# A change to a kernel

A Trainium2 kernel in raw Bass. Each change is traced through the code before it is run; then its result is given, and at the end why.

## The inputs

From the reference program:

~~~python
kernel_name = 'mk_gnn_preln_d4_gnn_r32_743ca8'
~~~

The reference program's inputs, by name, type and shape:

~~~text
x: float32 [625, 512]
src: int32 [20000]
dst: int32 [20000]
edge_type_10: int32 [20000]
edge_weight: float32 [20000]
node_vec1: float32 [625, 1]
L0_gnn_W1: float32 [512, 512]
L0_gnn_b1: float32 [512]
L0_gnn_W2: float32 [512, 512]
L0_gnn_b2: float32 [512]
L1_gnn_W1: float32 [512, 64]
L1_gnn_b1: float32 [64]
L1_gnn_W2: float32 [64, 512]
L1_gnn_b2: float32 [512]
L2_gnn_f_w1: float32 [64, 16]
L2_gnn_f_b1: float32 [16]
L2_gnn_f_w2: float32 [16, 16]
L2_gnn_f_b2: float32 [16]
L2_gnn_s1_w: float32 [4, 16, 512]
L2_gnn_s1_b: float32 [4, 512]
L2_gnn_b1_w: float32 [4, 16, 512]
L2_gnn_b1_b: float32 [4, 512]
L2_gnn_wq: float32 [4, 512, 512]
L2_gnn_bq: float32 [4, 512]
L2_gnn_wk: float32 [4, 512, 512]
L2_gnn_bk: float32 [4, 512]
L2_gnn_wv: float32 [4, 512, 512]
L2_gnn_bv: float32 [4, 512]
L2_gnn_wo: float32 [4, 512, 512]
L2_gnn_bo: float32 [4, 512]
L2_gnn_s2_w: float32 [4, 16, 512]
L2_gnn_s2_b: float32 [4, 512]
L2_gnn_b2_w: float32 [4, 16, 512]
L2_gnn_b2_b: float32 [4, 512]
L2_gnn_m_w1: float32 [4, 512, 512]
L2_gnn_m_b1: float32 [4, 512]
L2_gnn_m_w2: float32 [4, 512, 512]
L2_gnn_m_b2: float32 [4, 512]
L3_gnn_Wq: float32 [2, 512, 512]
L3_gnn_bq: float32 [2, 512]
L3_gnn_Wk: float32 [2, 512, 512]
L3_gnn_bk: float32 [2, 512]
L3_gnn_Wv: float32 [2, 512, 512]
L3_gnn_bv: float32 [2, 512]
L3_gnn_Ws: float32 [2, 512, 512]
L3_gnn_bs: float32 [2, 512]
L3_gnn_W1: float32 [512, 1024]
L3_gnn_b1: float32 [1024]
L3_gnn_W2: float32 [1024, 512]
L3_gnn_b2: float32 [512]
L3_gnn_ln_g: float32 [512]
L3_gnn_ln_b: float32 [512]
~~~

## The kernel

This version passes the check below. Parts that the changes do not touch are left out, as marked.

~~~python
from contextlib import ExitStack
import concourse.bass as bass
import numpy as np
from concourse import mybir
FP32, F32R = mybir.dt.float32, mybir.dt.float32r
BF16, FP16, I32 = mybir.dt.bfloat16, mybir.dt.float16, mybir.dt.int32
ALU = mybir.AluOpType
ACT = mybir.ActivationFunctionType
N, D, E = 625, 512, 20000
TILES, R = 5, 125
C = D // 128
H2 = 314
W = 2 * H2
# ... lines 14 to 17 left out
BLOCKS, HEADS2 = 4, 4
# ... lines 19 to 28 left out
PACK = 4096.0
# ... lines 30 to 32 left out
        self.filled, self.drained, counts = ring
        self.at = {n: (i % SLOTS, i // SLOTS) for i, n in enumerate(names)}
        assert len(self.at) == len(names)
        self.before = list(counts)
# ... lines 37 to 41 left out
    def wait_filled(self, eng, name, it=0):
# ... lines 43 to 45 left out
    def wait_drained(self, eng, name, it=0):
        eng.wait_ge(self.drained[self.at[name][0]], self.count(name, it) + 1)
    def acquire(self, eng, name, it=0):
# ... lines 49 to 52 left out
class Steps:
    def __init__(self, sem, per_body=0):
        self.sem, self.per_body, self.n, self.it = sem, per_body, 0, 0
    def body(self, it):
        assert isinstance(it, int) and it == 0 or self.n in (0, self.per_body), (self.sem, self.n)
        self.it, self.n = it, 0
    def done(self, ins):
        ins.then_inc(self.sem, 1)
        self.n += 1
    def wait(self, eng):
        eng.wait_ge(self.sem, self.it * self.per_body + self.n)
    def end(self):
        assert self.n == self.per_body, (self.n, self.per_body)
def halves(ap):
    return ap.rearrange("p (a b) -> p a b", a=2)
# ... lines 68 to 83 left out
def build(nc, a, out):
    sizes = dict(res=10240, mask=12576, w0=16384, w1=16384, w2=16384, yt=20480, qk=20096, v=20480,
                 p=12576, pt=25120, ot=20096, ws=8192, cond=2528, rows=6144, small=4096)
    origin, at = (nc.sbuf_base + 31) // 32 * 32, {}
    for name, size in sizes.items():
        at[name] = origin
# ... lines 90 to 103 left out
    def wide(s, p0=0, p1=128):
        return ps[s][p0:p1, :].rearrange("p (a b) -> p a b", a=2)[:, :, 0:H2]
    def blocks(s, n, p=128):
        return ps[s][0:p, 0:128 * n].rearrange("p (a b) -> p a b", a=n)[:, :, 0:R]
    res = sb("res", "res", [R, TILES, D])
    mask = sb("mask", "mask", [R, TILES, W])
    x = sb("x", "v", [R, TILES, D])
    x_spill = nc.dram_tensor("x_spill", [R, TILES, D], FP32, kind="Internal").ap()
# ... lines 112 to 117 left out
    rstd = small("rstd", [R, TILES])
    nmr = small("nmr", [R, TILES])
# ... lines 120 to 133 left out
    y1 = sb("y1", "p", [R, D], skip=2 * D * 4)
    y2 = sb("y2", "p", [R, 2, D], skip=3 * D * 4)
# ... lines 136 to 138 left out
    yt = pair("yt", "yt", [128, C, W])
# ... lines 140 to 146 left out
    cond = sb("cond", "cond", [128, W], F32R)
    ws_raw = sb("ws_raw", "ws", [128, 2, D])
    ws = sb("ws", "ws", [128, 2, D], F32R, 2 * D * 4)
    def sem(name):
        return nc.alloc_semaphore(name)
# ... lines 152 to 166 left out
    def pe_wide(pe, jobs, name, it, lhs, rhs, count, m=128, ready=None, parts=(0, 1)):
# ... lines 168 to 173 left out
    def pe_natural(pe, jobs, name, it, lhs, rhs, count, ready=None):
        s = jobs.acquire(pe, name, it)
        matmul3(pe, ps[s][0:R, 0:D], lhs, rhs, count, ready).then_inc(jobs.filled[s], 1)
    def pe_transposes(pe, jobs, name, it, source, count, rows_in, rows_out):
        s = jobs.acquire(pe, name, it)
        for b in range(count):
            ins = pe.transpose(ps[s][0:rows_out, 128 * b:128 * b + rows_in], source(b),
                               ident[0:rows_in, 0:rows_in])
        ins.then_inc(jobs.filled[s], 1)
    def t_slice(t):
        return slice(t * R, (t + 1) * R)
    def proj(weights, act):
        return (lambda c: (lambda i, kk: weights[i][:, kk, c * 128:(c + 1) * 128])), (lambda j, kk: act[j][:, kk, :])
    def split_weights(pool, steps, slot, split_sem, pieces=range(C), cols=D):
        for kk in pieces:
            own(pool)
            steps.done(pool.tensor_scalar(w[slot][0][:, kk, 0:cols], w_raw[slot][:, kk, 0:cols], 1.0, 1.0,
                                          ALU.mult, ALU.mult))
            steps.wait(pool)
            pool.tensor_tensor(w[slot][1][:, kk, 0:cols], w_raw[slot][:, kk, 0:cols],
                               w[slot][0][:, kk, 0:cols].bitcast(FP32), ALU.subtract).then_inc(split_sem, 1)
    def dve_stats(dve, steps, t, source, stats_done):
        steps.done(dve.bn_stats(stats[:, t, :], source))
        steps.wait(dve)
        own(dve)
        dve.bn_aggr(mv[:, t, :], stats[:, t, :]).then_inc(stats_done, 1)
    def pool_rstd(pool, steps, t, rstd_done):
        own(pool)
        steps.done(pool.tensor_scalar(rstd[:, t:t + 1], mv[:, t, 1:2], EPS, 1.0, ALU.add, ALU.mult))
        steps.wait(pool)
        steps.done(pool.tensor_tensor(rstd[:, t:t + 1], rstd[:, t:t + 1], neg_half[:, :], ALU.pow))
        steps.wait(pool)
        own(pool)
        pool.tensor_scalar(nmr[:, t:t + 1], mv[:, t, 0:1], rstd[:, t:t + 1], -1.0, ALU.mult,
                           ALU.mult).then_inc(rstd_done, 1)
    def act_hi(act, jobs, name, it, out_ap, in_ap, hi_done, bias=0.0):
        jobs.wait_filled(act, name, it)
        act.activation(out_ap, in_ap, ACT.Identity, bias=bias).then_inc(hi_done, 1)
# ... lines 212 to 268 left out
    def bank(n, cols=H2):
        return ps[n // 2][0:R, 512 * (n % 2):512 * (n % 2) + cols]
    s_ids, s_x, s_node, s_idf = sem("ids_loaded"), sem("x_loaded"), sem("node_made"), sem("ids_ready")
# ... lines 272 to 278 left out
    s_st, s_rs, s_hn, s_hh, s_hl = sem("a_stats"), sem("a_rstd"), sem("a_norm"), sem("a_hhi"), sem("a_hlo")
# ... lines 280 to 283 left out
    with nc.Block() as block:
# ... lines 285 to 299 left out
        def _(pool):
# ... lines 301 to 314 left out
            def add(c):
# ... lines 316 to 395 left out
        def _(act):
            act.wait_ge(s_x, 16)
            for t in range(TILES):
                act.wait_ge(s_rs, t + 1)
                act.activation(res[:, t, :], x[:, t, :], ACT.Relu, bias=nmr[:, t:t + 1],
                               scale=rstd[:, t:t + 1]).then_inc(s_hn, 1)
                act.wait_ge(s_hn, t + 1)
                act.activation(h_pair[0][:, t, :], res[:, t, :], ACT.Copy).then_inc(s_hh, 1)
            for c in range(CHUNKS):
                act.wait_ge(s_cf, c + 1)
                for m in range(TILES):
# ... lines 407 to 409 left out
                    act.activation(words[:, m, :], bank(n % 8), ACT.Copy).then_inc(s_words, 1)
                for m in range(TILES):
                    act.wait_ge(s_words, c * TILES + m + 1)
                    act.activation(quotient[:, m, :], words[:, m, :], ACT.Identity, bias=offset[:, 0:1],
                                   scale=1 / PACK).then_inc(s_quot, 1)
        @block.tensor
        def _(pe):
# ... lines 417 to 423 left out
            for c in range(CHUNKS):
# ... lines 425 to 434 left out
                pe.sem_inc(s_cf, 1)
# ... lines 436 to 450 left out
    gt = pair("gt", "rows", [128, W])
# ... lines 452 to 463 left out
    cond_hi = sb("cond_hi", "pt", [128, W], F32R, 7 * W * 4)
# ... lines 465 to 469 left out
    freq = sb("freq", "pt", [64, 1], FP32, CONST + W * 4 + 624)
    quarter = sb("quarter", "pt", [64, 1], FP32, CONST + W * 4 + 656)
    shift = sb("shift", "pt", [64, 1], FP32, CONST + W * 4 + 688)
# ... lines 473 to 479 stand in the diff
    jobs = Jobs(ring, names)
    s_hi, s_ai, s_relu, s_fd = sem("g_hi"), sem("g_ai_split"), sem("g_relu"), sem("g_f_split")
    s_row, s_xb, s_st, s_rs, s_hn = sem("g_rows"), sem("g_bias_added"), sem("g_stats"), sem("g_rstd"), sem("g_norm")
    s_pg, s_vg, s_w2, s_r, s_pad, s_w2z = (sem("g_pool_steps"), sem("g_dve_steps"), sem("g_w2_split"),
                                           sem("g_r_split"), sem("g_pads"), sem("g_w2_zeroed"))
    s_r1 = sem("g_b1row")
    s_in, s_k, s_fw, s_sp = sem("c_loaded"), sem("c_constants"), sem("c_f_w2_ready"), sem("spilled")
    s_max, s_ln, s_m = sem("c_clamped"), sem("c_logs"), sem("c_masks")
    s_ang, s_sin, s_ex, s_a1 = sem("c_angle"), sem("c_sin"), sem("c_exp"), sem("c_act1")
    s_c2, s_xs, s_wszero, s_wsz = sem("c_cond_hi"), sem("x_spilled"), sem("ws_zeroed"), sem("ws_constant_rows")
# ... lines 490 to 505 left out
    def split_ws(pool, steps):
# ... lines 507 to 513 left out
        pool.sem_inc(s_wss, 2)
    def load_row(sp, n, name, it):
        sp.dma_start(rows[n][:], block_of(name, it).to_broadcast([R, D])).then_inc(s_rows[n], 16)
    with nc.Block() as block:
        @block.sync
        def _(sp):
# ... lines 520 to 537 left out
            for quad in range(4):
                cols = slice(32 * quad, 32 * quad + COND)
                sp.dma_start(f_w2[0:COND, cols], a["L2_gnn_f_w2"]).then_inc(s_fw, 16)
                sp.dma_start(f_w2[COND:COND + 1, cols], a["L2_gnn_f_b2"].rearrange("(a n) -> a n", a=1)).then_inc(s_fw, 16)
                sp.dma_start(f_w2[COND:COND + 1, 32 * quad + COND:32 * quad + COND + 2],
                             act1[COND:COND + 1, 0:2]).then_inc(s_fw, 16)
# ... lines 544 to 555 left out
        def _(pool):
# ... lines 557 to 596 left out
            for t in range(TILES):
                pool.wait_ge(s_st, t + 1)
                pool_rstd(pool, steps, t, s_rs)
            jobs.wait_filled(pool, f"o{TILES - 1}")
            pool.memset(r_nat[0][:].bitcast(FP32), 0.0).then_inc(s_pad, 1)
            pool.memset(r_nat[1][:].bitcast(FP32), 0.0).then_inc(s_pad, 1)
            pool.wait_ge(s_pad, 5)
            pool.memset(r_nat[0][:, :, HID:HID + 1].bitcast(FP32), 1.0).then_inc(s_pad, 1)
            pool.wait_ge(s_wl2[0], 16)
            split_weights(pool, steps, 0, s_wsp[0])
            jobs.wait_filled(pool, "ga")
            for part in yt:
                steps.done(pool.memset(part[:, :, N:W].bitcast(FP32), 0.0))
            for t in range(TILES):
                pool.wait_ge(s_st, TILES + t + 1)
                pool_rstd(pool, steps, t, s_rs)
            jobs.wait_drained(pool, "c2")
            pool.wait_ge(s_fw, 12 * 16)
# ... lines 615 to 618 left out
        def _(act):
# ... lines 620 to 622 left out
            act.wait_ge(s_pad, 3)
            for t in range(TILES):
                s = jobs.wait_filled(act, f"b{t}")
                act.activation(mask[:, t, 0:N].rearrange("p (a b) -> p a b", a=TILES), blocks(s, TILES, R),
                               ACT.Copy).then_inc(s_hn, 1)
                act.activation(bi[0][:, t, 0:N].rearrange("p (a b) -> p a b", a=TILES), blocks(s, TILES, R),
                               ACT.Copy).then_inc(s_hi, 1)
            for c in range(C):
                s = jobs.at[f"g{c}"][0]
                act_hi(act, jobs, f"g{c}", 0, halves(agg[0][:, c, :]), wide(s), s_hi)
                for n in MASKS_AFTER_G[c]:
                    log(n)
            for c in range(C):
# ... lines 636 to 638 left out
                act.activation(halves(rtmp[:, c % 2, :]), wide(s), ACT.Relu,
                               bias=b0c[:, c:c + 1]).then_inc(jobs.drained[s], 1)
# ... lines 641 to 644 left out
            s = jobs.wait_filled(act, "c1")
            act.activation(halves(pre[:]), wide(s, 0, COND), ACT.Identity, bias=f_b1[:, 0:1]).then_inc(jobs.drained[s], 1)
            jobs.wait_drained(act, "c1")
            act.activation(sig[:], pre[:], ACT.Exp, scale=-1.0).then_inc(s_ex, 1)
            for t in range(TILES + 1):
                if t < TILES:
                    act.wait_ge(s_rs, t + 1)
                    act.activation(res[:, t, :], x[:, t, :], ACT.Relu, bias=nmr[:, t:t + 1],
                                   scale=rstd[:, t:t + 1]).then_inc(s_hn, 1)
# ... lines 654 to 664 stand in the diff
                               scale=rstd[:, t:t + 1]).then_inc(s_hn, 1)
        @block.vector
        def _(dve):
            steps = Steps(s_vg)
            hi = 0
            def lo(name, out_ap, in_ap, hi_ap):
                nonlocal hi
                hi += 1
                dve.wait_ge(s_hi, hi)
                s = jobs.at[name][0]
                dve.tensor_tensor(out_ap, in_ap(s), hi_ap.bitcast(FP32), ALU.subtract).then_inc(jobs.drained[s], 1)
            def make_mask(n):
                counts, over, t = (mask, SCALE2, n) if n < TILES else (cnt, SCALE3, n - TILES)
                if n < TILES:
                    dve.wait_ge(s_hn, TILES)
                else:
                    dve.wait_ge(s_ai, TILES)
                diagonal = counts[:, t, t_slice(t)]
                steps.done(dve.tensor_tensor(diagonal, diagonal, ident[0:R, 0:R], ALU.subtract))
# ... lines 684 to 691 left out
                dve.scalar_tensor_tensor(out=counts[:, t, :], in0=scratch[:], scalar=over, in1=counts[:, t, :],
                                         op0=ALU.mult, op1=ALU.add).then_inc(s_m, 1)
# ... lines 694 to 710 left out
            def act_one():
                dve.wait_ge(s_ex, 1)
                steps.done(dve.tensor_scalar(sig[:], sig[:], 1.0, None, ALU.add))
                steps.wait(dve)
                steps.done(dve.reciprocal(sig[:], sig[:]))
                steps.wait(dve)
                dve.tensor_tensor(act1[0:COND, :], pre[:], sig[:], ALU.mult).then_inc(s_a1, 1)
            dve.wait_ge(s_pad, 3)
# ... lines 719 to 725 left out
            for c in range(C):
# ... lines 727 to 729 left out
                dve.tensor_tensor(ft[1][:, c, :], rtmp[:, c % 2, :], ft[0][:, c, :].bitcast(FP32),
                                  ALU.subtract).then_inc(s_fd, 1)
# ... lines 732 to 735 left out
            def residual(name, t):
                s = jobs.wait_filled(dve, name)
                dve.tensor_tensor(x[:, t, :], ps[s][0:R, 0:D], x[:, t, :], ALU.add).then_inc(jobs.drained[s], 1)
            def lo_y(t):
                lo(f"y{t}", ht1[1][:, :, t_slice(t)], lambda s: blocks(s, C), ht1[0][:, :, t_slice(t)])
            for t in range(TILES):
                residual(f"o{t}", t)
                jobs.wait_drained(dve, f"o{t}")
                dve_stats(dve, steps, t, x[:, t, :], s_st)
                if t > 2:
# ... lines 746 to 753 stand in the diff
            dve.tensor_tensor(r_sum[:], ps[s][0:R, 0:TILES * HID].rearrange("p (a b) -> p a b", a=TILES),
                              b1row[:].rearrange("p (a b) -> p a b", a=1).to_broadcast([R, TILES, HID]),
                              ALU.add).then_inc(jobs.drained[s], 1)
            jobs.wait_drained(dve, "r")
            steps.done(dve.tensor_scalar(r_act[:], r_sum[:], 0.0, None, ALU.max))
            steps.wait(dve)
            steps.done(dve.tensor_copy(r_nat[0][:, :, 0:HID], r_act[:]))
# ... lines 761 to 775 stand in the diff
                pe_transposes(pe, jobs, f"b{t}", 0, lambda b: cnt[:, b, t_slice(t)], TILES, R, R)
            for c in range(C):
                pe_wide(pe, jobs, f"g{c}", 0, lambda i, kk: h_pair[i][:, kk, c * 128:(c + 1) * 128],
# ... lines 779 to 784 left out
            def condition(name):
                s = jobs.acquire(pe, name)
                for half in range(2):
                    cols = slice(half * H2, half * H2 + H2)
                    if name == "c1":
                        ins = pe.matmul(ps[s][0:COND, 512 * half:512 * half + H2], f_w1[:], emb[:, cols], start=True,
                                        stop=True)
                    else:
                        ins = pe.matmul(ps[s][:, 512 * half:512 * half + H2], f_w2[:], act1[0:COND + 1, cols],
                                        start=True, stop=True)
                ins.then_inc(jobs.filled[s], 1)
            def r_tile(t):
# ... lines 797 to 803 stand in the diff
                               lambda j, kk: w[1][j][:, kk, :], C,
                               None if t else lambda kk: pe.wait_ge(s_fd, kk + 1))
                elif name[0] == "y":
                    pe.wait_ge(s_hn, TILES + t + 1)
                    pe_transposes(pe, jobs, name, 0, lambda b: res[:, t, b * 128:(b + 1) * 128], C, R, 128)
                    if t >= 2:
                        r_tile(t - 1)
                elif name == "r":
# ... lines 812 to 828 stand in the diff
                           lambda j, kk: w_l1[1 + j][:, W2COL:W2COL + D], 1)
    if STOP == 3:
        return dump(nc, out, res)
# ... lines 832 to 836 left out
    ln2 = ["o0", "o1", "n2_0", "o2", "n2_1", "a2_0", "o3", "n2_2", "a2_1", "o4", "n2_3", "a2_2", "n2_4"]
    names += ln2 + ["f0", "f1", "a2_3", "a2_4", "f2", "f3"] + [f"p{t}" for t in range(TILES)]
    before_p = [n for n in names if n[0] != "f" and n not in {f"p{t}" for t in range(TILES)}]
# ... lines 840 to 845 stand in the diff
    hi_index = {n: i for i, n in enumerate(n for n in names if n[0] in "aqkt" or n[:2] == "pv")}
    s_hi, s_st, s_rs, s_hn = sem("m_hi"), sem("m_stats"), sem("m_rstd"), sem("m_norm")
    s_ex, s_ri, s_sc = sem("m_exp"), sem("m_inverse"), sem("m_scaled")
    s_vh, s_vd, s_fd, s_xb = sem("m_v_hi"), sem("m_v_split"), sem("m_f_split"), sem("m_bias_added")
    s_pm, s_vm, s_xb2, s_w2h = sem("m_pool_steps"), sem("m_dve_steps"), sem("m_bias2_added"), sem("m_w2_hi")
    POOL_STEPS, DVE_STEPS = 2 * 2 * TILES + 6 + 5 * C, 2 * (2 * TILES) + UNITS + C + 0
    def body(eng, run, last_differs):
        n = BLOCKS - 1 if last_differs else BLOCKS
        with eng.Fori(0, n) as it:
            run(it, True)
        if last_differs:
            run(BLOCKS - 1, False)
    with nc.Block() as block:
        @block.sync
        def _(sp):
            for n, name in enumerate(("L2_gnn_bv", "L2_gnn_bo", "L2_gnn_m_b2")):
                load_row(sp, n, name, 0)
            def run(it, more):
# ... lines 864 to 877 left out
                if more:
# ... lines 879 to 884 left out
                    sp.wait_ge(s_xb2, it * TILES + TILES)
# ... lines 886 to 888 left out
                else:
                    jobs.wait_drained(sp, f"s{HEADS2 - 1}_{TILES - 1}", it)
                    sp.dma_start(xe[:], x_spill).then_inc(s_x, 16)
                    sp.dma_start(mask[:], mask_spill).then_inc(s_mask, 16)
                    jobs.wait_filled(sp, f"o{TILES - 1}", it)
                    load_w(sp, 0, "L3_gnn_Wv", 0, s_wl3)
# ... lines 895 to 900 stand in the diff
            def run(it, more):
                steps.body(it)
                def add_row(n, t):
                    pool.wait_ge(s_hn, it * 2 * TILES + TILES)
                    pool.wait_ge(s_rows[n], it * 16 + 16)
                    pool.tensor_tensor(res[:, t, :], res[:, t, :], rows[n][:], ALU.add).then_inc(s_xb, 1)
                def weights(n, loads, pieces=range(C)):
                    pool.wait_ge(s_wl2[n], it * 32 + 16 * loads)
                    split_weights(pool, steps, n, s_wsp[n], pieces)
                for t in range(TILES):
                    pool.wait_ge(s_st, it * 2 * TILES + t + 1)
                    pool_rstd(pool, steps, t, s_rs)
# ... lines 913 to 926 left out
                for t in range(TILES):
                    pool.wait_ge(s_st, it * 2 * TILES + TILES + t + 1)
                    pool_rstd(pool, steps, t, s_rs)
                if more:
                    jobs.wait_filled(pool, f"n2_{TILES - 1}", it)
                    pool.wait_ge(s_wsl, (it * 2 + 3) * WS_DMAS * 16)
# ... lines 933 to 941 stand in the diff
            dve.wait_ge(s_hn, it * 2 * TILES + norm_index * TILES + t + 1)
            if t > 0:
                jobs.wait_drained(dve, f"{name[:3]}{t - 1}", it)
            steps.done(dve.tensor_tensor(y1[:], xn[:, t % 2, :], ps[s][0:R, 0:D], ALU.mult))
            steps.wait(dve)
            dve.tensor_tensor(y2[:, t % 2, :], y1[:], ps[s][0:R, D:2 * D], ALU.add).then_inc(jobs.drained[s], 1)
        @block.vector
        def _(dve):
            first = Steps(sem("m_dve_first"))
            for t in range(TILES):
                dve_stats(dve, first, t, res[:, t, :], s_st)
            steps = Steps(s_vm, DVE_STEPS)
            def run(it, more):
                steps.body(it)
                def wait_hi(name):
                    dve.wait_ge(s_hi, it * len(hi_index) + hi_index[name] + 1)
                    return jobs.at[name][0]
                def prob_lo(name):
                    if name:
                        t = int(name[3])
                        s = wait_hi(name)
                        dve.tensor_tensor(pt_view(1, t), blocks(s, TILES, R), pt_view(0, t).bitcast(FP32),
                                          ALU.subtract).then_inc(jobs.drained[s], 1)
                held = None
                for name in before_p:
# ... lines 967 to 971 left out
                    elif kind == "a":
                        t = int(name[3])
                        s = wait_hi(name)
                        dve.tensor_tensor(yt[1][:, :, t_slice(t)], blocks(s, C), yt[0][:, :, t_slice(t)].bitcast(FP32),
                                          ALU.subtract).then_inc(jobs.drained[s], 1)
                    elif kind == "v":
# ... lines 978 to 982 left out
                        dve.tensor_tensor(vtmp[:, t % 2, :], ps[s][0:R, 0:D], rows[0][:], ALU.add).then_inc(jobs.drained[s], 1)
# ... lines 984 to 987 left out
                    elif kind in "qk":
                        h = int(name[1])
                        s = wait_hi(name)
                        buf, bias = (q, bq2) if kind == "q" else (k, bk2)
                        dve.scalar_tensor_tensor(out=halves(buf[h % 2][1][:]), in0=wide(s),
                                                 scalar=bias[:, bass.ds(it * C + h, 1)],
                                                 in1=halves(buf[h % 2][0][:]).bitcast(FP32), op0=ALU.add,
                                                 op1=ALU.subtract).then_inc(jobs.drained[s], 1)
# ... lines 996 to 1005 left out
                    elif kind == "p":
                        h = int(name[2])
                        s = wait_hi(name)
                        dve.tensor_tensor(halves(ot[1][:, h, :]), wide(s), halves(ot[0][:, h, :]).bitcast(FP32),
                                          ALU.subtract).then_inc(jobs.drained[s], 1)
                    elif kind == "o":
# ... lines 1012 to 1014 left out
                for c in range(C):
                    dve.wait_ge(s_w2h, it * C + c + 1)
                    dve.tensor_tensor(w[2][1][:, c, :], w_raw[2][:, c, :], w[2][0][:, c, :].bitcast(FP32),
                                      ALU.subtract).then_inc(s_wsp[2], 1)
                    for t in range(c, TILES, C):
                        dve.wait_ge(s_hn, it * 2 * TILES + 2 * TILES)
                        dve.wait_ge(s_rows[2], it * 16 + 16)
                        dve.tensor_tensor(res[:, t, :], res[:, t, :], rows[2][:], ALU.add).then_inc(s_xb2, 1)
                    jobs.wait_drained(dve, f"f{c}", it)
                    steps.done(dve.tensor_copy(ht[0][:, c, :], ftmp[:, c % 2, :]))
                    steps.wait(dve)
                    dve.tensor_tensor(ht[1][:, c, :], ftmp[:, c % 2, :], ht[0][:, c, :].bitcast(FP32),
# ... lines 1027 to 1032 stand in the diff
                dve.wait_ge(s_vh, it * TILES + t + 1)
                dve.tensor_tensor(v[1][:, t, :], vtmp[:, t % 2, :], v[0][:, t, :].bitcast(FP32),
                                  ALU.subtract).then_inc(s_vd, 1)
            def residual(dve, steps, it, name, t):
                s = jobs.wait_filled(dve, name, it)
                dve.tensor_tensor(res[:, t, :], ps[s][0:R, 0:D], res[:, t, :], ALU.add).then_inc(jobs.drained[s], 1)
                jobs.wait_drained(dve, name, it)
                dve_stats(dve, steps, t, res[:, t, :], s_st)
            body(dve, run, False)
        @block.scalar
        def _(act):
            def run(it, more):
                for name in before_p:
                    kind = name[0]
                    s = jobs.at[name][0]
                    if kind == "n":
                        t, first = int(name[3]), name[1] == "1"
                        index = 0 if first else TILES
                        act.wait_ge(s_rs, it * 2 * TILES + index + t + 1)
                        if t >= 2:
                            jobs.wait_drained(act, f"{name[:3]}{t - 2}", it)
                        act.activation(xn[:, t % 2, :], res[:, t, :], ACT.Identity, bias=nmr[:, t:t + 1],
                                       scale=rstd[:, t:t + 1]).then_inc(s_hn, 1)
                    elif kind == "a":
                        act_hi(act, jobs, name, it, yt[0][:, :, t_slice(int(name[3]))], blocks(s, C), s_hi)
                    elif kind == "v":
# ... lines 1059 to 1061 left out
                        act.activation(v[0][:, t, :], vtmp[:, t % 2, :], ACT.Copy).then_inc(s_vh, 1)
                    elif kind in "qk":
                        h = int(name[1])
                        buf, bias = (q, bq2) if kind == "q" else (k, bk2)
                        act_hi(act, jobs, name, it, halves(buf[h % 2][0][:]), wide(s), s_hi, bias[:, bass.ds(it * C + h, 1)])
                    elif kind == "s":
                        act_exp(act, jobs, int(name[1]) * TILES + int(name[3]), it, s_ex)
                    elif kind == "t":
                        act_hi(act, jobs, name, it, pt_view(0, int(name[3])), blocks(s, TILES, R), s_hi)
                    elif kind == "p":
                        act_hi(act, jobs, name, it, halves(ot[0][:, int(name[2]), :]), wide(s), s_hi)
                for c in range(C):
                    act.wait_ge(s_wl2[2], it * 32 + 32)
                    act.activation(w[2][0][:, c, :], w_raw[2][:, c, :], ACT.Copy).then_inc(s_w2h, 1)
                    s = jobs.wait_filled(act, f"f{c}", it)
                    if c >= 2:
                        act.wait_ge(s_fd, it * C + c - 1)
# ... lines 1079 to 1084 stand in the diff
                pe.wait_ge(s_wsp[n], it * 2 * C + which * C)
            def run(it, more):
                lhs_q, rhs_y = proj(w[1], yt)
                lhs_k, _ = proj(w[2], yt)
                for name in names:
                    kind = name[0]
                    if kind == "n":
# ... lines 1092 to 1094 left out
                        for n in range(2):
                            ins = pe.matmul(ps[s][0:R, D * n:D * n + D], cond[:, t_slice(t)], ws[:, n, :], start=True,
                                            stop=True)
                        ins.then_inc(jobs.filled[s], 1)
                    elif kind == "a":
                        t = int(name[3])
                        jobs.wait_drained(pe, f"n{name[1:]}", it)
                        pe_transposes(pe, jobs, name, it, lambda b: y2[:, t % 2, b * 128:(b + 1) * 128], C, R, 128)
                    elif kind == "v":
# ... lines 1104 to 1134 left out
                    elif kind == "f":
# ... lines 1136 to 1144 left out
                    else:
# ... lines 1146 to 1148 left out
                        pe_natural(pe, jobs, name, it, lambda i, kk: ht[i][:, kk, t_slice(t)],
                                   lambda j, kk: w[2][j][:, kk, :], C,
                                   None if t else lambda kk: pe.wait_ge(s_fd, it * C + kk + 1))
            body(pe, run, False)
    if STOP == 4:
        return dump(nc, out, res)
# ... lines 1155 to 1163 stand in the diff
    with nc.Block() as block:
        @block.sync
# ... lines 1166 to 1190 stand in the diff
                dve.tensor_tensor(yt[1][:, :, t_slice(t)], blocks(s, C), yt[0][:, :, t_slice(t)].bitcast(FP32),
# ... lines 1192 to 1213 stand in the diff
        return ([f"q{h // 2 + 1}"] if h // 2 + 1 < C else []) if h % 2 == 0 else [f"w{h // 2}"] if h < 6 else []
    names = [f"v{t}" for t in range(TILES)] + ["q0", "k0"] + attention_jobs(HEADS3, spot1, spot2)
    jobs = Jobs(ring, names, LAYERS)
# ... lines 1217 to 1219 left out
    s_hi, s_ex, s_ri, s_sc = sem("t_hi"), sem("t_exp"), sem("t_inverse"), sem("t_scaled")
# ... lines 1221 to 1229 left out
    def load_half(sp, n, src):
        sp.dma_start(w_raw[n][:], src.rearrange("(c p) n -> p c n", p=128)).then_inc(s_wl3[n], 16)
    with nc.Block() as block:
        @block.sync
        def _(sp):
            def run(it, more):
# ... lines 1236 to 1241 left out
                if more:
                    load_w(sp, 1, "L3_gnn_Wq", it + 1, s_wl3)
# ... lines 1244 to 1246 left out
                if more:
                    load_w(sp, 2, "L3_gnn_Wk", it + 1, s_wl3)
# ... lines 1249 to 1251 left out
                if more:
                    load_w(sp, 0, "L3_gnn_Wv", it + 1, s_wl3)
                else:
                    load_half(sp, 0, a["L3_gnn_W2"][0:D, :])
            layers(sp, run)
        @block.gpsimd
        def _(pool):
# ... lines 1259 to 1266 stand in the diff
                    pool_scale(pool, u, it, UNITS3, s_ri, s_sc)
                    for n, from_unit, loads, per_layer in ((0, 3, 2, 2), (1, 28, 2, 1), (2, 32, 2, 1)):
                        if from_unit <= u < from_unit + C:
                            pool.wait_ge(s_wl3[n], it * 16 * per_layer + 16 * loads)
                            split_weights(pool, steps, n, s_wsp3[n], [u - from_unit])
                pool.wait_ge(s_wl3[0], it * 32 + 48)
                split_weights(pool, steps, 0, s_wsp3[0])
# ... lines 1274 to 1276 left out
        def _(dve):
            steps = Steps(s_vt, UNITS3)
            dve.sem_inc(s_xt, 1)
            def run(it):
                steps.body(it)
                def wait_hi(name):
                    dve.wait_ge(s_hi, it * len(hi_index3) + hi_index3[name] + 1)
                    return jobs.at[name][0]
                def v_lo(t):
                    dve.wait_ge(s_vh, it * TILES + t + 1)
                    dve.tensor_tensor(v[1][:, t, :], xn[:, t % 2, :], v[0][:, t, :].bitcast(FP32),
                                      ALU.subtract).then_inc(s_vd, 1)
                def prob_lo(name):
                    if name:
                        t = int(name[3])
                        s = wait_hi(name)
                        dve.tensor_tensor(pt_view(1, t), blocks(s, TILES, R), pt_view(0, t).bitcast(FP32),
                                          ALU.subtract).then_inc(jobs.drained[s], 1)
                held = None
                for name in names:
# ... lines 1297 to 1299 left out
                    if kind == "v":
# ... lines 1301 to 1305 left out
                        dve.tensor_tensor(xn[:, t % 2, :], ps[s][0:R, 0:D], rows[0][:], ALU.add).then_inc(jobs.drained[s], 1)
# ... lines 1307 to 1310 left out
                    elif kind in "qk":
                        c = int(name[1])
                        s = wait_hi(name)
                        buf, bias = (q, bq3) if kind == "q" else (k, bk3)
                        dve.scalar_tensor_tensor(out=halves(buf[c % 2][1][:]), in0=wide(s),
                                                 scalar=bias[:, bass.ds(it * C + c, 1)],
                                                 in1=halves(buf[c % 2][0][:]).bitcast(FP32), op0=ALU.add,
                                                 op1=ALU.subtract).then_inc(jobs.drained[s], 1)
# ... lines 1319 to 1330 left out
                    else:
# ... lines 1332 to 1338 left out
                        if kind == "w":
                            dve.scalar_tensor_tensor(out=halves(acc[:, c, :]), in0=wide(s),
                                                     scalar=bs3[:, bass.ds(it * C + c, 1)], in1=halves(acc[:, c, :]),
                                                     op0=ALU.add, op1=ALU.add).then_inc(jobs.drained[s], 1)
                        else:
                            dve.tensor_tensor(halves(acc[p0:p1, c, :]), wide(s, p0, p1), halves(acc[p0:p1, c, :]),
                                              ALU.add).then_inc(jobs.drained[s], 1)
                for c in range(C):
                    dve.wait_ge(s_xh, it * C + c + 1)
                    dve.tensor_tensor(yt[1][:, c, :], acc[:, c, :], yt[0][:, c, :].bitcast(FP32),
                                      ALU.subtract).then_inc(s_xt, 1)
# ... lines 1350 to 1352 left out
        def _(act):
            def run(it):
                act.wait_ge(s_xt, it * C + 1)
                for c in range(C):
                    act.activation(acc[:, c, :], enc[:, c, :], ACT.Copy).then_inc(s_acc, 1)
                for name in names:
                    kind = name[0]
                    s = jobs.at[name][0]
                    if kind == "v":
                        t = int(name[1])
                        jobs.wait_drained(act, name, it)
                        act.activation(v[0][:, t, :], xn[:, t % 2, :], ACT.Copy).then_inc(s_vh, 1)
                    elif kind in "qk":
# ... lines 1366 to 1372 stand in the diff
                    elif kind == "t":
                        act_hi(act, jobs, name, it, pt_view(0, int(name[3])), blocks(s, TILES, R), s_hi)
                for c in range(C):
# ... lines 1376 to 1378 left out
                    act.activation(yt[0][:, c, :], acc[:, c, :], ACT.Copy).then_inc(s_xh, 1)
            layers_alike(act, run)
        @block.tensor
        def _(pe):
            def run(it):
                pe.wait_ge(s_xt, it * C + 1)
                ops = {n: proj(w[slot], yt) for n, slot in (("q", 1), ("k", 2), ("w", 0))}
                for name in names:
                    kind = name[0]
                    if kind == "v":
                        t = int(name[1])
                        if t == 0:
                            pe.wait_ge(s_wsp3[0], it * 2 * C + C)
                        pe_natural(pe, jobs, name, it, lambda i, kk: yt[i][:, kk, t_slice(t)],
                                   lambda j, kk: w[0][j][:, kk, :], C)
                    elif kind in "qkw":
                        c = int(name[1])
                        if c == 0 and kind == "w":
                            pe.wait_ge(s_wsp3[0], it * 2 * C + 2 * C)
                        elif c == 0:
                            pe.wait_ge(s_wsp3[1 if kind == "q" else 2], it * C + C)
# ... lines 1400 to 1423 left out
    jobs = Jobs(ring, names)
    s_st, s_rs, s_hn, s_hi, s_fd = sem("d_stats"), sem("d_rstd"), sem("d_norm"), sem("d_hi"), sem("d_f_split")
    s_pd, s_vd_, s_n, s_nb, s_xo = sem("d_pool_steps"), sem("d_dve_steps"), sem("d_affine"), sem("d_bias_added"), sem("d_xo_loaded")
    s_xs, s_o, s_out = sem("d_residual"), sem("d_result"), sem("d_stored")
    def lo_t(dve, t):
        dve.wait_ge(s_hi, t + 1)
        s = jobs.at[f"a{t}"][0]
        dve.tensor_tensor(yt[1][:, :, t_slice(t)], blocks(s, C), yt[0][:, :, t_slice(t)].bitcast(FP32),
                          ALU.subtract).then_inc(jobs.drained[s], 1)
# ... lines 1433 to 1435 left out
    with nc.Block() as block:
# ... lines 1437 to 1509 left out
        def _(act):
# ... lines 1511 to 1513 left out
            def normalise(t, n):
# ... lines 1515 to 1517 left out
                act.activation(xn[:, t % 2, :], z[:, t, :], ACT.Identity, bias=nmr[:, t:t + 1],
                               scale=rstd[:, t:t + 1]).then_inc(s_hn, 1)
# ... lines 1520 to 1524 left out
            for c in range(2 * C):
# ... lines 1526 to 1528 left out
                act.activation(halves(ftmp[:, c % 2, :]), wide(s), ACT.Relu,
                               bias=b1c3[:, c:c + 1]).then_inc(jobs.drained[s], 1)
# ... lines 1531 to 1586 left out
~~~

## The check

Each version is built for the chip and then run in the instruction-level simulator with its race detector on. The run must end, and the outputs must be finite and agree with the reference within bounds. A version can fail by a data race, a semaphore race, a deadlock, NaN or inf, wrong values, a read of memory that it has not written, or a refusal by the build. The simulator fills memory that was never written with NaN and refuses most reads of bytes that still belong to an earlier tile. The race detector takes semaphore waits and drains, with what follows from them, as order. Queue order serves between TensorE's matmuls and transposes, except in the row-tile case below; on another engine it does not order a compute instruction's write after an earlier compute instruction's read, whatever the distance. It also counts as data races, when nothing orders them, two engines on one PSUM bank and 32-partition quadrant, reads included; two matmuls from different row tiles of one tiling mode into one bank and quadrant; and two Pool instructions in which different Q7 cores both read or both write the same 16 partitions, the cores being counted from each operand's start partition. A wait on an engine's compute instruction covers its earlier compute instructions. Most reads of SBUF or PSUM bytes last written under another tensor's name are refused, padding included.

## Change 1, to the kernel above

~~~diff
--- before.py
+++ after.py
@@ -473,7 +473,7 @@
     TWO_PI_HIGH = 6.28125
     TWO_PI_LOW = 2 * np.pi - TWO_PI_HIGH
     names = [f"b{t}" for t in range(TILES)] + [f"g{c}" for c in range(C)] + [f"f{c}" for c in range(C)]
-    tail = ["o0", "o1", "c1", "o2", "o3", "y0", "o4", "y1", "r", "y2", "y3", "y4", "c2", "ga"]
+    tail = ["o0", "o1", "c1", "o2", "o3", "y0", "o4", "y1", "r", "y2", "y3", "y4", "ga", "c2"]
     names += tail
     names += [f"p{t}" for t in range(TILES)]
     ring = ([sem(f"slot{s}_filled") for s in range(SLOTS)], [sem(f"slot{s}_drained") for s in range(SLOTS)], [0] * SLOTS)
@@ -654,11 +654,11 @@
                 if t > 0:
                     s = jobs.at[f"y{t - 1}"][0]
                     act_hi(act, jobs, f"y{t - 1}", 0, ht1[0][:, :, t_slice(t - 1)], blocks(s, C), s_hi)
+            s = jobs.at["ga"][0]
+            act_hi(act, jobs, "ga", 0, halves(gt[0][:]), wide(s), s_hi)
             s = jobs.wait_filled(act, "c2")
             act.activation(halves(cond[0:64, :]), wide(s, 0, 64), ACT.Copy).then_inc(s_c2, 1)
             act.activation(halves(cond_hi[64:128, :]), wide(s, 64, 128), ACT.Copy).then_inc(s_c2, 1)
-            s = jobs.at["ga"][0]
-            act_hi(act, jobs, "ga", 0, halves(gt[0][:]), wide(s), s_hi)
             for t in range(TILES):
                 act.wait_ge(s_rs, TILES + t + 1)
                 act.activation(res[:, t, :], x[:, t, :], ACT.Relu, bias=nmr[:, t:t + 1],
@@ -746,8 +746,6 @@
                     lo_y(t - 3)
             for t in range(2, TILES):
                 lo_y(t)
-                if t == 3:
-                    act_one()
             s = jobs.wait_filled(dve, "r")
             dve.wait_ge(s_r1, 16)
             dve.wait_ge(s_pad, 6)
@@ -761,15 +759,17 @@
             steps.wait(dve)
             dve.tensor_tensor(r_nat[1][:, :, 0:HID], r_act[:], r_nat[0][:, :, 0:HID].bitcast(FP32),
                               ALU.subtract).then_inc(s_r, 1)
+            act_one()
             lo("ga", halves(gt[1][:]), wide, halves(gt[0][:]))
-            dve.wait_ge(s_c2, 2)
-            s = jobs.at["c2"][0]
-            dve.tensor_tensor(halves(cond[64:128, :]), wide(s, 64, 128), halves(cond_hi[64:128, :].bitcast(FP32)),
-                              ALU.subtract).then_inc(jobs.drained[s], 1)
             for t in range(TILES):
                 residual(f"p{t}", t)
                 jobs.wait_drained(dve, f"p{t}")
                 dve_stats(dve, steps, t, x[:, t, :], s_st)
+                if t == 1:
+                    dve.wait_ge(s_c2, 2)
+                    s = jobs.at["c2"][0]
+                    dve.tensor_tensor(halves(cond[64:128, :]), wide(s, 64, 128), halves(cond_hi[64:128, :].bitcast(FP32)),
+                                      ALU.subtract).then_inc(jobs.drained[s], 1)
         @block.tensor
         def _(pe):
             for t in range(TILES):
@@ -797,7 +797,7 @@
                 jobs.wait_drained(pe, f"y{t}")
                 return matmul3(pe, ps[r_slot][0:R, t * HID:(t + 1) * HID], lambda i, kk: ht1[i][:, kk, t_slice(t)],
                                lambda j, kk: w_l1[1 + j][:, kk * HID:(kk + 1) * HID], C)
-            for name in tail[:-1]:
+            for name in tail[:-2]:
                 t = int(name[1]) if name != "r" else 0
                 if name[0] == "o":
                     pe_natural(pe, jobs, name, 0, lambda i, kk: ft[i][:, kk, t_slice(t)],
@@ -812,17 +812,16 @@
                     pe.wait_ge(s_w2, 1)
                     r_slot = jobs.acquire(pe, "r")
                     r_tile(0)
-                elif name == "c1":
+                else:
                     pe.wait_ge(s_sin, 1)
                     condition(name)
-                else:
-                    r_tile(TILES - 1).then_inc(jobs.filled[r_slot], 1)
-                    pe.wait_ge(s_a1, 1)
-                    pe.wait_ge(s_fw, 12 * 16)
-                    condition(name)
+            r_tile(TILES - 1).then_inc(jobs.filled[r_slot], 1)
             pe.wait_ge(s_r, 1)
             pe.wait_ge(s_ai, TILES)
             pe_wide(pe, jobs, "ga", 0, lambda i, kk: r_nat[i][:, kk, :], ai, TILES)
+            pe.wait_ge(s_a1, 1)
+            pe.wait_ge(s_fw, 12 * 16)
+            condition("c2")
             jobs.wait_drained(pe, "ga")
             for t in range(TILES):
                 pe_natural(pe, jobs, f"p{t}", 0, lambda i, kk: gt[i][:, t_slice(t)],
@@ -840,6 +839,7 @@
     jobs = Jobs(ring, names, BLOCKS)
     UNITS = HEADS2 * TILES
     xe = sb("xe", "qk", [R, TILES, D])
+    s_xin, s_sp, s_h = sem("m_x_added"), sem("sum_spilled"), sem("h_copied")
     s_x, s_mask = sem("x_loaded_again"), sem("mask_loaded")
     s_wl3 = [sem(f"l3_w{n}_loaded") for n in range(3)]
     s_wsp3 = [sem(f"l3_w{n}_split") for n in range(3)]
@@ -895,6 +895,9 @@
                     jobs.wait_filled(sp, f"f{C - 1}", it)
                     load_w(sp, 1, "L3_gnn_Wq", 0, s_wl3)
             body(sp, run, True)
+            for t in range(TILES):
+                jobs.wait_drained(sp, f"p{t}", BLOCKS - 1)
+                sp.dma_start(x_spill[:, t, :], res[:, t, :]).then_inc(s_sp, 16)
         @block.gpsimd
         def _(pool):
             steps = Steps(s_pm, POOL_STEPS)
@@ -933,9 +936,17 @@
                     split_ws(pool, steps)
                     weights(0, 3)
                     steps.end()
+                    pool.sem_inc(s_xin, TILES)
                 else:
+                    pool.wait_ge(s_x, 16)
+                    pool.wait_ge(s_xb2, it * TILES + TILES)
+                    for t in range(TILES):
+                        pool.tensor_tensor(res[:, t, :], res[:, t, :], xe[:, t, :], ALU.add).then_inc(s_xin, 1)
                     pool.wait_ge(s_wl3[0], 16)
                     split_weights(pool, steps, 0, s_wsp3[0])
+                    for t in range(TILES):
+                        pool.wait_ge(s_st, BLOCKS * 2 * TILES + t + 1)
+                        pool_rstd(pool, steps, t, s_rs)
             body(pool, run, True)
         def modulate(dve, steps, it, name, t, norm_index):
             s = jobs.wait_filled(dve, name, it)
@@ -1027,6 +1038,7 @@
                                       ALU.subtract).then_inc(s_fd, 1)
                 for t in range(TILES):
                     dve.wait_ge(s_xb2, it * TILES + TILES)
+                    dve.wait_ge(s_xin, it * TILES + TILES)
                     residual(dve, steps, it, f"p{t}", t)
                 steps.end()
             def v_lo(dve, it, t):
@@ -1079,6 +1091,10 @@
                     act.activation(halves(ftmp[:, c % 2, :]), wide(s), ACT.Relu,
                                    bias=bm2[:, bass.ds(it * C + c, 1)]).then_inc(jobs.drained[s], 1)
             body(act, run, False)
+            for t in range(TILES):
+                act.wait_ge(s_rs, BLOCKS * 2 * TILES + t + 1)
+                act.activation(xe[:, t, :], res[:, t, :], ACT.Relu, bias=nmr[:, t:t + 1],
+                               scale=rstd[:, t:t + 1]).then_inc(s_hn, 1)
         @block.tensor
         def _(pe):
             def weights_ready(n, it, which):
@@ -1155,9 +1171,7 @@
     enc = sb("enc", "ot", [128, C, W])
     acc = sb("acc", "ot", [128, C, W], FP32, C * W * 4)
     jobs = Jobs(ring, [f"a{t}" for t in range(TILES)])
-    s_st, s_rs, s_hn, s_sum = sem("e_stats"), sem("e_rstd"), sem("e_norm"), sem("e_sum")
-    s_hi, s_enc, s_pad, s_sp = sem("e_hi"), sem("e_enc"), sem("e_pads"), sem("e_spilled")
-    s_pe_, s_ve_ = sem("e_pool_steps"), sem("e_dve_steps")
+    s_hi, s_enc, s_pad = sem("e_hi"), sem("e_enc"), sem("e_pads")
     s_row3 = [sem(f"l3_row{n}_loaded") for n in range(3)]
     def load_row3(sp, n, src):
         sp.dma_start(rows[n][:], src).then_inc(s_row3[n], 16)
@@ -1166,25 +1180,13 @@
         def _(sp):
             load_w(sp, 2, "L3_gnn_Wk", 0, s_wl3)
             load_row3(sp, 0, block_of("L3_gnn_bv", 0).to_broadcast([R, D]))
-            sp.wait_ge(s_sum, TILES)
-            sp.dma_start(x_spill, xe[:]).then_inc(s_sp, 16)
+            sp.wait_ge(s_sp, 16 * TILES)
+            sp.dma_start(res[:], xe[:]).then_inc(s_h, 16)
         @block.gpsimd
         def _(pool):
-            steps = Steps(s_pe_)
             pool.memset(enc[:, :, N:W], 0.0).then_inc(s_pad, 1)
-            for t in range(TILES):
-                pool.wait_ge(s_st, t + 1)
-                pool_rstd(pool, steps, t, s_rs)
-            pool.wait_ge(s_wl3[1], 16)
-            split_weights(pool, steps, 1, s_wsp3[1])
         @block.vector
         def _(dve):
-            steps = Steps(s_ve_)
-            dve.wait_ge(s_x, 16)
-            for t in range(TILES):
-                dve.tensor_tensor(xe[:, t, :], xe[:, t, :], res[:, t, :], ALU.add).then_inc(s_sum, 1)
-                dve.wait_ge(s_sum, t + 1)
-                dve_stats(dve, steps, t, xe[:, t, :], s_st)
             for t in range(TILES):
                 dve.wait_ge(s_hi, t + 1)
                 s = jobs.at[f"a{t}"][0]
@@ -1192,22 +1194,14 @@
                                   ALU.subtract).then_inc(jobs.drained[s], 1)
         @block.scalar
         def _(act):
-            def transposed(t):
+            for t in range(TILES):
                 s = jobs.wait_filled(act, f"a{t}")
+                act.activation(yt[0][:, :, t_slice(t)], blocks(s, C), ACT.Copy).then_inc(s_hi, 1)
                 act.activation(enc[:, :, t_slice(t)], blocks(s, C), ACT.Copy).then_inc(s_enc, 1)
-                act.activation(yt[0][:, :, t_slice(t)], blocks(s, C), ACT.Copy).then_inc(s_hi, 1)
-            for t in range(TILES):
-                act.wait_ge(s_rs, t + 1)
-                act.activation(res[:, t, :], xe[:, t, :], ACT.Relu, bias=nmr[:, t:t + 1],
-                               scale=rstd[:, t:t + 1]).then_inc(s_hn, 1)
-                if t > 0:
-                    transposed(t - 1)
-            transposed(TILES - 1)
         @block.tensor
         def _(pe):
             for t in range(TILES):
-                pe.wait_ge(s_hn, t + 1)
-                pe_transposes(pe, jobs, f"a{t}", 0, lambda b: res[:, t, b * 128:(b + 1) * 128], C, R, 128)
+                pe_transposes(pe, jobs, f"a{t}", 0, lambda b: xe[:, t, b * 128:(b + 1) * 128], C, R, 128)
     def spot1(h):
         return [f"k{h // 2 + 1}"] if h % 2 and h // 2 + 1 < C else ["w3"] if h == 6 else []
     def spot2(h):
@@ -1259,8 +1253,9 @@
             per = 2 * C + C + C
             steps = Steps(s_pt, per)
             first = Steps(sem("t_pool_first"))
-            pool.wait_ge(s_wl3[2], 16)
-            split_weights(pool, first, 2, s_wsp3[2])
+            for n in (1, 2):
+                pool.wait_ge(s_wl3[n], 16)
+                split_weights(pool, first, n, s_wsp3[n])
             def run(it, more):
                 steps.body(it)
                 for u in range(UNITS3):
@@ -1366,7 +1361,7 @@
                         c = int(name[1])
                         buf, bias = (q, bq3) if kind == "q" else (k, bk3)
                         if name == "q0":
-                            act.wait_ge(s_sp, 16)
+                            act.wait_ge(s_h, 16)
                         act_hi(act, jobs, name, it, halves(buf[c % 2][0][:]), wide(s), s_hi, bias[:, bass.ds(it * C + c, 1)])
                     elif kind == "s":
                         act_exp(act, jobs, int(name[1]) * TILES + int(name[3]), it, s_ex)
~~~

### Trace

**Step 1. Hunks in order.**
- `tail`: `ga` and `c2` swap, so their PSUM slots change.
- GNN ACT: the `ga` hi half goes ahead of the two `c2` copies.
- GNN DVE: `act_one()` moves after the `r` split; the `c2` low half moves into the `p` loop at `t == 1`.
- GNN PE: `tail[:-2]`; `ga` is issued before the waits for `c2` and its matmuls.
- M: `s_xin, s_sp, s_h` are new. SP spills `res` to `x_spill` per tile; Pool adds `xe` to `res` and makes five rstd; DVE waits `s_xin`; ACT writes ReLU(norm) into `xe`.
- E: seven semaphores go, and sum, stats, rstd and normalise go with them. SP copies `xe` to `res`; the order of the two ACT copies changes; PE transposes `xe`.
- T: Pool also splits slot 1; `q0` waits `s_h`.

**Step 2. Slots of `ga` and `c2`.** There are 5 + 4 + 4 = 13 names before `tail`, and 8 banks in two-bank slots give 4 slots. Index 24 `y4` is slot 0, 25 `ga` slot 1, 26 `c2` slot 2, 27 `p0` slot 3, 28 `p1` slot 0, 29 `p2` slot 1, 30 `p3` slot 2. Can `p3` block on `c2`? DVE drains `c2` after `p1`; PE needs that drain only at `p3`. ACT fills `s_c2` after `c2` is filled, which needs `s_a1`. DVE reaches `act_one` once `r` is split, and `s_ex` comes from an ACT instruction ahead of the `y` copies. No cycle is left.

**Step 3. The hi counter.** `lo("ga")` waits on the next `s_hi` value. ACT's hi order is y0 to y4, then `ga`; the `c2` copies use `s_c2`. DVE takes the `y` tiles and then `ga`, so the numbers match.

**Step 4. Does "`ga` filled" still cover what it covered?** Pool's `jobs.wait_filled(pool, "ga")` guards memsets of the `yt` pads. It used to imply that the `c2` matmuls were over, and now it does not. The placement of `act1`, `f_w2`, `pre` and `sig` is in lines left out, so no overlap is claimed. The same holds for `gt` in `rows`, now written before `c2`.

**Step 5. M, `s_xin`.** In the loop Pool does `pool.sem_inc(s_xin, TILES)`: 5, 10, 15 after it = 0, 1, 2. In the last run five `tensor_tensor` instructions add up to 20. DVE waits `it * TILES + TILES`: 5, 10, 15, 20. The last-run adds come after `pool.wait_ge(s_xb2, 20)`, which DVE can meet only in its own run 3, after its wait for 15. No foreign increment can fill an earlier wait. Whether Pool's end-of-iteration waits (`s_wsl`, `weights(0, 3)`) depend on SP loads that themselves wait on `p` tiles lies in lines 879 to 888, left out.

**Step 6. M, `res` and `xe`.** SP loads `xe` after `s3_4` drains; Pool waits `s_x` 16 and `s_xb2` 20, then adds. DVE adds the PSUM tile after `s_xin` 20, giving the same sum as the removed `xe + res`. `res`, `xe` are SBUF operands, legal on Pool. Statistics: `first` gives 5 increments and each block gives 10, so the last `p` tiles produce 41 to 45; Pool and ACT wait `BLOCKS * 2 * TILES + t + 1` = 41 to 45. ACT then overwrites `xe[:, t, :]`; its chain of waits runs `s_xin`, `s_st`, `s_rs`, so Pool's reads are over.

**Step 7. The spill.** `x_spill` is written after `wait_drained(p{t}, 3)`. Its earlier read signalled `s_x`, on which Pool waited, and DVE waited on Pool. Five DMAs of 16 give 80, the value `sp.wait_ge(s_sp, 16 * TILES)` asks for. The Trainium skill, in the page on DMA, says that only the full count tells that all data landed; 80 is the full count of all five. `res` is then rewritten from `xe`, and `q0` waits `s_h` 16 before ACT writes the `qk` region. That order holds.

**Step 8. E, inputs to PE.** The waits on `s_hn` are gone. `xe` was written by ACT in the M block, and the end of that block stands between. The first four transposes take free slots; `a4` takes slot 0 again after `a0` drains.

**Step 9. E, the two ACT copies.** Before, ACT wrote `enc` first, then `yt[0]` with `.then_inc(s_hi, 1)`; a wait on `s_hi` therefore covered both reads of the PSUM bank. Now:

`act.activation(yt[0][:, :, t_slice(t)], blocks(s, C), ACT.Copy).then_inc(s_hi, 1)`
`act.activation(enc[:, :, t_slice(t)], blocks(s, C), ACT.Copy).then_inc(s_enc, 1)`

DVE does `dve.wait_ge(s_hi, t + 1)` and then `tensor_tensor` with `blocks(s, C)` as input. For t = 0: slot 0, `ps[0][0:128, 0:512]`, one whole 2 KiB bank in all four quadrants. After the first copy `s_hi` = 1, so DVE starts; ACT is at that moment free to start the `enc` copy from the same bank. Does any wait part them? Does DVE wait on `s_enc`? The E vector block printed has only the `s_hi` wait, and `s_enc` stands after the second copy. The same happens at t = 2 (slot 2) and t = 4 (slot 0).

The Trainium skill's PSUM page states that two engines reading one bank and quadrant at once collide, reads against reads included, ScalarE with VectorE among them. The check counts that as a data race.

**Step 10. A second effect of the same swap.** DVE's `.then_inc(jobs.drained[s], 1)` for `a0` lets PE write `a4` into slot 0. That drain no longer covers ACT's `enc` read of `a0`. ACT is probably far past it by then, yet no semaphore orders the two.

**Step 11. T.** Pool now splits slots 1 and 2 before `run`; `s_wl3[1]` is loaded in M, and `s_wsp3[1]` gets its C increments from that split. PE's `q` wait of C is met.

**Step 12. Weighing.** The GNN and M changes close on printed lines, apart from placements and SP lines left out. The unordered PSUM reads of step 9 exist on every tile, and the detector needs only the missing order. The forecast is a data race: ACT's `enc` copy against DVE's low-half subtraction in one PSUM bank.

Verdict before the run: it fails with a data race (chance of passing: 4 in 100).

### Result

The version failed with a data race.

~~~text
PsumBankConflict: PSUM bank conflict (core 0): DVE READ(ps0) and the earlier Activation READ(ps0) both use PSUM bank 0, partitions 0-31, and nothing orders them: the earlier instruction is Activation instruction #456 and engine DVE is only synchronized with Activation instructions through #455.
Prior Instruction I-6138 : ACT Activation out=[dt.float32@enc_6110_set:[[2512, 128], [628, 4], [1, 125]]] in=[dt.float32@ps0_set:[[1024, 128], [128, 4], [1, 125]], 0, 1, 0] func=ActivationFunctionType.Copy  update:S[e_enc]++1
Current Instruction I-6125 : DVE TensorTensor wait:S[e_hi]>=1 out=[dt.float32r@yt_lo_86_set:[[2512, 128], [628, 4], [1, 125]]] in=[dt.float32@ps0_set:[[1024, 128], [128, 4], [1, 125]], dt.float32@yt_hi_85_set:[[2512, 128], [628, 4], [1, 125]]] op=AluOpType.subtract  update:S[slot0_drained]++1
~~~

## Trying a fix

Step 9 found this fault: Activation #456 is the `enc` copy of `a0`, which reads `ps0` after `s_hi` has reached 1, while DVE's wait `e_hi>=1` covers Activation only through #455, the `yt[0]` copy. The repair puts the `enc` copy first again, so that the wait spans both reads; that also closes step 10.

~~~diff
--- before.py
+++ after.py
@@ -1197,6 +1197,6 @@
             for t in range(TILES):
                 s = jobs.wait_filled(act, f"a{t}")
+                act.activation(enc[:, :, t_slice(t)], blocks(s, C), ACT.Copy).then_inc(s_enc, 1)
                 act.activation(yt[0][:, :, t_slice(t)], blocks(s, C), ACT.Copy).then_inc(s_hi, 1)
-                act.activation(enc[:, :, t_slice(t)], blocks(s, C), ACT.Copy).then_inc(s_enc, 1)
         @block.tensor
         def _(pe):
~~~

With `enc` copied first, `s_hi` at t + 1 covers both ACT reads of the bank, and DVE's drain then covers them for `a4`. No count changes. The remaining risk is a fault that this one hid: the L3 block, with `s_h` guarding the `qk` region and Pool splitting slots 1 and 2, has probably not been reached, and some of its lines are left out. The earlier blocks raised nothing before this message, so a pass is more likely than not. Chance of passing: 80 in 100.

The patched version passed the check.

The run confirms that with the `enc` copy first nothing in the check fails, the L3 block included; the patched version was not run on a chip. The patch cures the fault by real order and adds no wait. It gives up one part of the change, the early `yt[0]` copy: DVE's low half again starts only after both ACT copies. The rest of the change stands, though no run tested its hunks alone.

## Why change 1 failed

The rule that decides the case is the check's: two engines on one PSUM bank and 32-partition quadrant conflict, reads included, unless something orders them. In the kernel before the change the `enc` copy stood ahead of the `yt[0]` copy, and a wait on an engine's compute instruction covers its earlier compute instructions, so `s_hi` protected both reads.

The Trainium skill's PSUM page supports the rule for the chip: ScalarE-read against VectorE-read on one bank and quadrant raised `PSUM_COLLISION`, and colliding readers mostly get wrong data. A chip run would be exposed whenever the two reads overlap; this kernel on a chip is not run.

The trace in hindsight. The forecast was right, and step 9 decided it.

Step 10's second fault, `a4` reusing slot 0 without an order after ACT's `enc` read of `a0`, rests on printed lines for all but PE's wait for the slot: DVE's drain of `a0` waits only on `s_hi` 1, which the `enc` copy now comes after. The message names only the pair of step 9, and PE's acquire lines are left out, so the run does not confirm it separately. The repair orders that read too, so the patched version lacks it.

Steps 4 and 5 left doubts on omitted lines; the patched version's pass settles them for the simulator.

To carry over. When one engine's accesses to a PSUM bank and quadrant are reordered, check that the wait before another engine's access there still covers the last of them, since reads against reads conflict too.
